# A change to a kernel

A Trainium2 kernel in raw Bass. Each change is traced through the code before it is run; then its result is given, and at the end why.

## The inputs

From the reference program:

~~~python
kernel_name = 'mk_xattn_ffn_d1_seqx_r8_5ab14e'
~~~

The reference program's inputs, by name, type and shape:

~~~text
x: float32 [4, 256, 256]
itok_BxS_13_99985: int32 [4, 256]
ctx_2048: float32 [4, 256, 256]
L0_ffn_gate_W_packed: int32 [2048, 128]
L0_ffn_gate_scales: float32 [2048, 8]
L0_ffn_up_W_packed: int32 [2048, 128]
L0_ffn_up_scales: float32 [2048, 8]
L0_ffn_down_W_packed: int32 [256, 1024]
L0_ffn_down_scales: float32 [256, 64]
~~~

## The kernel

This version passes the check below.

~~~python
import concourse.bass as bass
from concourse import mybir
from contextlib import ExitStack
P = 128
TOKENS, D = 1024, 256
TT = TOKENS // P
KT = D // P
CHUNK = 512
CT = CHUNK // P
E = 4
EF = E * 256
QI = E * KT
EI = 2 * QI
PER_EXPERT = 12500 // E
EPS = 1e-5
WARM_UP = 10
N = 2048
NT = N // P
NPAIR = NT // 2
BLOCK = 32
FP4_SHIFT = 64.0
EARLY = 2
LATE = NPAIR - EARLY
H_AT = {5: 2, 6: 3, 14: 4, 15: 5}
W_AT = {7: 0, 8: 1, 12: 2, 13: 3}
STATS_AT = {1: (1, 0), 2: (1, 1), 10: (2, 0), 11: (2, 1)}
NORM_AT = {3: (1, 0), 4: (1, 1), 12: (2, 0), 13: (2, 1)}
MASK_AT = {4: 4, 5: 5, 6: 6, 7: 7}
DECODE_AT = {5: 0, 9: 1}
def xattn_ffn(nc, x, tok, ctx_w, gate_w, gate_s, up_w, up_s, down_w, down_s, out):
    fp32, f32r, bf16 = mybir.dt.float32, mybir.dt.float32r, mybir.dt.bfloat16
    i32, u16, fp8 = mybir.dt.int32, mybir.dt.uint16, mybir.dt.float8e4
    ALU, ACT = mybir.AluOpType, mybir.ActivationFunctionType
    ds = bass.ds
    stack = ExitStack()
    with stack:
        def sb(name, shape, dt):
            return stack.enter_context(nc.sbuf_tensor(name, shape, dt))
        def sem(name):
            return stack.enter_context(nc.semaphore(name))
        x_sb = sb("x_sb", [P, TT, D], fp32)
        pick = sb("pick", [TT, TT, P], bf16)
        ident = sb("ident", [P, P], fp32)
        neg_half = sb("neg_half", [P, TT], fp32)
        zeros = sb("zeros", [P, CHUNK], bf16)
        warm = sb("warm", [1, 2], fp32)
        stats = sb("stats", [P, TT, 6], fp32)
        mean_var = sb("mean_var", [P, TT, 2], fp32)
        var = sb("var", [P, TT], fp32)
        rstd = sb("rstd", [P, TT], fp32)
        ctx_sb = sb("ctx_sb", [P, TT * D], fp32)
        def all_masks(words):
            return words.bitcast(bf16).rearrange("p (j e t) -> p j e t", j=CT, e=E)
        d_pk = sb("d_pk", [P, KT * N // 2], i32)
        words = CT * E * P // 2
        small = d_pk[0:TT, words:]
        tok_sb = small[:, 0:P]
        below = small[:, P:3 * P].bitcast(fp32).rearrange("j (k t) -> j k t", k=2)
        mask_row = small[:, 3 * P:5 * P].bitcast(bf16).rearrange("j (e t) -> j e t", e=E)
        mask = (all_masks(d_pk[:, 0:words]), all_masks(ctx_sb[:, 0:words]))
        outT_sb = ctx_sb[:, 0:KT * CHUNK].rearrange("p (h t) -> p h t", h=KT)
        h_sb = sb("h_sb", [P, CT, D], fp32)
        cT_hi = sb("cT_hi", [P, KT, EF], f32r)
        cT_lo = sb("cT_lo", [P, KT, EF], f32r)
        hT_hi = sb("hT_hi", [P, KT, TOKENS], f32r)
        hT_lo = sb("hT_lo", [P, KT, TOKENS], f32r)
        act_sb = sb("act_sb", [P, 2, CHUNK], fp32)
        prod_sb = sb("prod_sb", [P, 2, CHUNK], fp32)
        prod_hi = sb("prod_hi", [P, 2, CHUNK], f32r)
        prod_lo = sb("prod_lo", [P, 2, CHUNK], f32r)
        gu_pk = sb("gu_pk", [P, 2, NT * 128], i32)
        gu_sc = sb("gu_sc", [P, 2, NPAIR, 16], fp32)
        d_sc = sb("d_sc", [P, KT * N // BLOCK], fp32)
        d_scx = sb("d_scx", [P, KT, 128], fp32)
        code_hi = sb("code_hi", [P, 512], u16)
        code_lh = sb("code_lh", [P, 512], u16)
        code_mag = sb("code_mag", [P, 512], u16)
        code_sgn = sb("code_sgn", [P, 512], u16)
        gu_code = sb("gu_code", [P, 512], u16)
        d_code = sb("d_code", [P, 256], u16)
        gu_nat = sb("gu_nat", [P, 2, 2, D], fp32)
        d_nat = sb("d_nat", [P, KT, 2, P], fp32)
        wgu_hi = sb("wgu_hi", [P, 2, KT, N], f32r)
        wgu_lo = sb("wgu_lo", [P, 2, KT, N], f32r)
        wd_hi = sb("wd_hi", [P, NT * D], f32r)
        wd_lo = sb("wd_lo", [P, NT * D], f32r)
        bank = [stack.enter_context(nc.psum_tensor(f"bank{b}", [P, 512], fp32)) for b in range(8)]
        ps_z = bank[0:2]
        ps_y = (bank[4:6], bank[2:4])
        ps_gate, ps_up, ps_o = (bank[0], bank[2]), (bank[1], bank[3]), bank[4:6]
        ps_h, ps_w = bank[6], bank[7]
        ps_mask = bank[4:6] + bank[2:4] + bank[2:4] * 2
        ps_out = (bank[6], bank[7])
        s_tok = sem("s_tok")
        s_x, s_ctx = [sem("s_x0"), sem("s_x1"), sem("s_x2")], [sem("s_ctx0"), sem("s_ctx1")]
        s_gusc, s_dsc = sem("s_gusc"), sem("s_dsc")
        s_gupk, s_dpk = [sem("s_gupk0"), sem("s_gupk1")], sem("s_dpk")
        s_out = [sem(f"s_out{n}") for n in range(4)]
        warm_ok = sem("warm_ok")
        pick_ok, ident_ok, pow_ok = sem("pick_ok"), sem("ident_ok"), sem("pow_ok")
        scales_ok = sem("scales_ok")
        mask_step, mask_rows = sem("mask_step"), sem("mask_rows")
        mask_ps, mask_ok = sem("mask_ps"), sem("mask_ok")
        ln_step = sem("ln_step")
        var_ready = sem("var_ready")
        rstd_ready = sem("rstd_ready")
        cT_ps, cT_hi_ok, cT_lo_ok = sem("cT_ps"), sem("cT_hi_ok"), sem("cT_lo_ok")
        h_ready = sem("h_ready")
        h_ps, h_hi_ok, h_lo_ok = sem("h_ps"), sem("h_hi_ok"), sem("h_lo_ok")
        z_ready = sem("z_ready")
        silu_ready = sem("silu_ready")
        a_ready = sem("a_ready")
        am_ready = sem("am_ready")
        a_hi_ok, a_lo_ok = sem("a_hi_ok"), sem("a_lo_ok")
        y_done = sem("y_done")
        x1_ready = sem("x1_ready")
        gu_step, d_step = sem("gu_step"), sem("d_step")
        gu_codes, d_codes = sem("gu_codes"), sem("d_codes")
        gu_nat_ok, d_nat_ok = sem("gu_nat_ok"), sem("d_nat_ok")
        w_ps, w_hi_ok, w_lo_ok = sem("w_ps"), sem("w_hi_ok"), sem("w_lo_ok")
        gate_ready, up_ready = sem("gate_ready"), sem("up_ready")
        gelu_ready = sem("gelu_ready")
        inter_ready = sem("inter_ready")
        i_hi_ok, i_lo_ok = sem("i_hi_ok"), sem("i_lo_ok")
        o_ready = sem("o_ready")
        outT_ok = sem("outT_ok")
        out_ps = sem("out_ps")
        res_ready = sem("res_ready")
        def piece_gu_late(t, m):
            return 2 * EARLY + 3 * t + 1 + m
        def piece_d_early(t):
            return 2 * EARLY + 3 * t
        def piece_d_late(t):
            return 2 * EARLY + 2 * LATE + t
        def piece_d(t):
            return piece_d_early(t) if t < LATE else piece_d_late(t)
        def finished(batch, half):
            t0 = CT * (batch % 2)
            return slice(2 * half, 2 * half + 2) if batch == 0 else slice(t0, t0 + CT)
        x_v = x.rearrange("(j p) d -> p j d", p=P)
        out_v = out.rearrange("(j p) d -> p j d", p=P)
        chunk_cols = [slice(c * CHUNK, (c + 1) * CHUNK) for c in range(2)]
        block = stack.enter_context(nc.Block())
        @block.sync
        def _(sp):
            ctx_v = ctx_w.rearrange("(b p) c -> p b c", p=P)
            ctx_blocks = ctx_sb[:, :].rearrange("p (b c) -> p b c", b=TT)
            for half in range(2):
                tiles = slice(2 * half, 2 * half + 2)
                sp.dma_start(x_sb[:, tiles, :], x_v[:, tiles, :]).then_inc(s_x[half], 16)
            sp.dma_start(tok_sb[:, :], tok.rearrange("(j p) -> j p", p=P)).then_inc(s_tok, 16)
            for half in range(2):
                blocks = slice(CT * half, CT * half + CT)
                sp.dma_start(ctx_blocks[:, blocks, :], ctx_v[:, blocks, :]).then_inc(s_ctx[half], 16)
            sp.dma_start(x_sb[:, CT:TT, :], x_v[:, CT:TT, :]).then_inc(s_x[2], 16)
            for m, s in enumerate((gate_s, up_s)):
                sp.dma_start(gu_sc[:, m, :, :],
                             s.rearrange("(p g i) b -> p g (i b)", g=NPAIR, i=2)).then_inc(s_gusc, 16)
            sp.dma_start(d_sc[:, :].rearrange("p (h b) -> p h b", h=KT),
                         down_s.rearrange("(h p) b -> p h b", p=P)).then_inc(s_dsc, 16)
            for part in range(2):
                cols = slice(part * N // 2, (part + 1) * N // 2)
                for m, w in enumerate((gate_w, up_w)):
                    sp.dma_start(gu_pk[:, m, cols],
                                 w.rearrange("(p i) c -> p (i c)", i=NT)[:, cols]).then_inc(s_gupk[part], 16)
            sp.wait_ge(mask_ok, TT)
            sp.wait_ge(am_ready, QI)
            sp.dma_start(d_pk[:, :].rearrange("p (h c) -> p h c", h=KT),
                         down_w.rearrange("(h p) c -> p h c", p=P)).then_inc(s_dpk, 16)
            for n in range(4):
                sp.wait_ge(res_ready, n + 1)
                sp.dma_start(out_v[:, 2 * n:2 * n + 2, :], x_sb[:, 2 * n:2 * n + 2, :]).then_inc(s_out[n], 16)
            for n in range(4):
                sp.wait_ge(s_out[n], 16)
        @block.gpsimd
        def _(pool):
            nc.gpsimd.memset(zeros[:, :], 0.0).then_inc(warm_ok, 1)
            nc.gpsimd.memset(pick[:, :, :], 0.0).then_inc(pick_ok, 1)
            nc.gpsimd.memset(ident[:, :], 0.0).then_inc(ident_ok, 1)
            nc.gpsimd.memset(neg_half[:, :], -0.5).then_inc(pow_ok, 1)
            pool.wait_ge(pick_ok, 1)
            nc.gpsimd.affine_select(out=pick[:, :, :], in_=pick[:, :, :], compare_op=ALU.not_equal, fill=1.0,
                                    base=0, pattern=[[-1, TT], [0, P]], channel_multiplier=1).then_inc(pick_ok, 1)
            pool.wait_ge(ident_ok, 1)
            nc.gpsimd.affine_select(out=ident[:, :], in_=ident[:, :], compare_op=ALU.not_equal, fill=1.0,
                                    base=0, pattern=[[-1, P]], channel_multiplier=1).then_inc(ident_ok, 1)
            pool.wait_ge(pow_ok, 1)
            def inv_std(batch, half=1):
                pool.wait_ge(var_ready, half + 1 if batch == 0 else batch + 2)
                t = finished(batch, half)
                nc.gpsimd.tensor_tensor(rstd[:, t], var[:, t], neg_half[:, t], ALU.pow).then_inc(rstd_ready, 1)
            def masked(n):
                c, e = n // QI, n % QI // KT
                pool.wait_ge(a_ready, n + 1)
                if n % QI == 0:
                    pool.wait_ge(mask_ok, CT * (c + 1))
                item = prod_sb[:, n % 2, :].rearrange("p (j t) -> p j t", j=CT)
                nc.gpsimd.tensor_tensor(item, item, mask[c][:, :, e, :],
                                        ALU.mult).then_inc(am_ready, 1)
            def dequant_gu(g):
                pool.wait_ge(gu_codes, g + 1)
                for m in range(2):
                    nc.gpsimd.tensor_tensor(
                        gu_nat[:, m, :, :].rearrange("p i (b c) -> p (i b) c", c=BLOCK),
                        gu_code[:, 256 * m:256 * (m + 1)].bitcast(fp8).rearrange("p (b c) -> p b c", c=BLOCK),
                        gu_sc[:, m, g, :].unsqueeze(2).to_broadcast([P, 16, BLOCK]),
                        ALU.mult).then_inc(gu_nat_ok, 1)
            def dequant_d(g):
                pool.wait_ge(d_codes, g + 1)
                nc.gpsimd.tensor_tensor(
                    d_nat[:, :, :, :].rearrange("p h i q -> p h q i"),
                    d_code[:, :].bitcast(fp8).rearrange("p (h q i) -> p h q i", h=KT, i=2),
                    d_scx[:, :, :].unsqueeze(3).to_broadcast([P, KT, P, 2]),
                    ALU.mult).then_inc(d_nat_ok, 1)
            def lo_inter(n, u):
                pool.wait_ge(i_hi_ok, n + 1)
                nc.gpsimd.tensor_tensor(prod_lo[:, u, :], prod_sb[:, u, :], prod_hi[:, u, :].bitcast(fp32),
                                        ALU.subtract).then_inc(i_lo_ok, 1)
            inv_std(0, 0)
            inv_std(0, 1)
            masked(0)
            masked(1)
            masked(2)
            inv_std(1)
            pool.wait_ge(s_gusc, 32)
            nc.gpsimd.tensor_scalar(gu_sc[:, :, :, :].rearrange("p m g b -> p (m g b)"),
                                    gu_sc[:, :, :, :].rearrange("p m g b -> p (m g b)"),
                                    FP4_SHIFT, 1.0, ALU.mult, ALU.mult).then_inc(scales_ok, 1)
            pool.wait_ge(s_dsc, 16)
            nc.gpsimd.tensor_scalar(d_scx[:, :, :].rearrange("p h (b s) -> p (h b) s", s=2),
                                    d_sc[:, :].unsqueeze(2).to_broadcast([P, KT * N // BLOCK, 2]),
                                    FP4_SHIFT, 1.0, ALU.mult, ALU.mult).then_inc(scales_ok, 1)
            pool.wait_ge(scales_ok, 2)
            for n in range(3, EI):
                masked(n)
                if n in DECODE_AT:
                    dequant_gu(DECODE_AT[n])
                if n == 11:
                    inv_std(2)
            dequant_d(0)
            for t in range(NPAIR):
                if t < LATE:
                    dequant_gu(t + EARLY)
                lo_inter(2 * t, 0)
                if t + 1 < NPAIR:
                    dequant_d(t + 1)
                lo_inter(2 * t + 1, 1)
                if t == 1:
                    inv_std(3)
            with pool.Fori(NPAIR, 2 * NPAIR) as t:
                for u in range(2):
                    lo_inter(2 * t + u, u)
        def products(psum, terms, first=True, last=True):
            n = 0
            for w_hi, w_lo, m_hi, m_lo in terms:
                for w, m in ((w_hi, m_hi), (w_hi, m_lo), (w_lo, m_hi)):
                    mm = nc.tensor.matmul(psum, w, m, start=first and n == 0,
                                          stop=last and n == 3 * len(terms) - 1, skip_group_check=True)
                    n += 1
            return mm
        @block.tensor
        def _(pe):
            def spread_mask(j):
                if j >= CT:
                    pe.wait_ge(mask_ok, j - 1)
                nc.tensor.matmul(ps_mask[j][:, :], pick[:, j, :], mask_row[:, :, :],
                                 start=True, stop=True).then_inc(mask_ps, 1)
            def transpose_h(piece, psum, taken=None):
                pe.wait_ge(h_ready, CT * (piece // 2 + 1))
                if taken is not None:
                    pe.wait_ge(h_lo_ok, taken)
                for j in range(CT):
                    mm = nc.tensor.transpose(psum[:, j * P:(j + 1) * P],
                                             h_sb[:, j, piece % 2 * P:(piece % 2 + 1) * P], ident[:, :])
                mm.then_inc(h_ps, 1)
            def transpose_gu(g, m, piece):
                if piece:
                    pe.wait_ge(w_lo_ok, piece)
                pe.wait_ge(gu_nat_ok, 2 * g + m + 1)
                for kt in range(KT):
                    for i in range(2):
                        c = (2 * kt + i) * P
                        mm = nc.tensor.transpose(ps_w[:, c:c + P], gu_nat[:, m, i, kt * P:(kt + 1) * P],
                                                 ident[:, :])
                mm.then_inc(w_ps, 1)
            def transpose_d(g, piece):
                pe.wait_ge(w_lo_ok, piece)
                pe.wait_ge(d_nat_ok, g + 1)
                for i in range(2):
                    for hb in range(KT):
                        c = (2 * i + hb) * P
                        mm = nc.tensor.transpose(ps_w[:, c:c + P], d_nat[:, hb, i, :], ident[:, :])
                mm.then_inc(w_ps, 1)
            def expert_in(n):
                c, q = n // QI, n % QI
                if n >= 2:
                    pe.wait_ge(a_ready, n - 1)
                for kt in range(KT):
                    if n == 0:
                        pe.wait_ge(cT_lo_ok, kt + 1)
                    if q == 0:
                        pe.wait_ge(h_lo_ok, 2 * c + kt + 1)
                    mm = products(ps_z[n % 2][:, :],
                                  [(cT_hi[:, kt, q * P:(q + 1) * P], cT_lo[:, kt, q * P:(q + 1) * P],
                                    hT_hi[:, kt, chunk_cols[c]], hT_lo[:, kt, chunk_cols[c]])],
                                  first=kt == 0, last=kt == KT - 1)
                mm.then_inc(z_ready, 1)
            def expert_out(n):
                c, e, f = n // QI, n % QI // KT, n % KT
                pe.wait_ge(a_lo_ok, n + 1)
                for j in range(CT):
                    cols = slice(j * P, (j + 1) * P)
                    mm = products(ps_y[c][j // 2][:, j % 2 * D:(j % 2 + 1) * D],
                                  [(prod_hi[:, n % 2, cols], prod_lo[:, n % 2, cols],
                                    cT_hi[:, f, e * D:(e + 1) * D], cT_lo[:, f, e * D:(e + 1) * D])],
                                  first=n % QI == 0 and j % 2 == 0, last=n % QI == QI - 1)
                mm.then_inc(y_done, 1)
            def gate_up(n):
                c, i = n // NT, n % NT
                for m, (psum, ready) in enumerate(((ps_gate, gate_ready), (ps_up, up_ready))):
                    products(psum[n % 2][:, :],
                             [(wgu_hi[:, m, kt, i * P:(i + 1) * P], wgu_lo[:, m, kt, i * P:(i + 1) * P],
                               hT_hi[:, kt, chunk_cols[c]], hT_lo[:, kt, chunk_cols[c]]) for kt in range(KT)]
                             ).then_inc(ready, 1)
            def down(n):
                i, u = n % NT, n % 2
                w = [slice(i * D + hb * P, i * D + (hb + 1) * P) for hb in range(KT)]
                pe.wait_ge(i_hi_ok, n + 1)
                for hb in range(KT):
                    nc.tensor.matmul(ps_o[hb][:, :], wd_hi[:, w[hb]], prod_hi[:, u, :], start=i == 0, stop=False)
                    nc.tensor.matmul(ps_o[hb][:, :], wd_lo[:, w[hb]], prod_hi[:, u, :], start=False, stop=False)
                pe.wait_ge(i_lo_ok, n + 1)
                for hb in range(KT):
                    mm = nc.tensor.matmul(ps_o[hb][:, :], wd_hi[:, w[hb]], prod_lo[:, u, :], start=False,
                                          stop=i == NT - 1)
                    if i == NT - 1:
                        mm.then_inc(o_ready, 1)
            def transpose_out(c):
                pe.wait_ge(outT_ok, KT * (c + 1))
                for pair in range(2):
                    for j in range(2):
                        for hb in range(KT):
                            t = (2 * pair + j) * P
                            mm = nc.tensor.transpose(ps_out[pair][:, (2 * j + hb) * P:(2 * j + hb + 1) * P],
                                                     outT_sb[:, hb, t:t + P], ident[:, :])
                    mm.then_inc(out_ps, 1)
            pe.wait_ge(warm_ok, 1)
            for n in range(WARM_UP):
                nc.tensor.matmul(bank[6][:, :], zeros[:, 0:P], zeros[:, :], start=True, stop=True)
            pe.wait_ge(ident_ok, 2)
            def transpose_c(half):
                pe.wait_ge(s_ctx[half], 16)
                for kt in range(KT):
                    for b in range(4):
                        r = (4 * half + b) * D + kt * P
                        mm = nc.tensor.transpose(bank[2 * half + kt][:, b * P:(b + 1) * P],
                                                 ctx_sb[:, r:r + P], ident[:, :])
                    mm.then_inc(cT_ps, 1)
            transpose_c(0)
            pe.wait_ge(pick_ok, 2)
            pe.wait_ge(mask_rows, 1)
            for j in range(CT):
                spread_mask(j)
            for j in range(CT):
                pe.wait_ge(h_ready, j + 1)
                for kt, psum in enumerate((ps_h, ps_w)):
                    mm = nc.tensor.transpose(psum[:, j * P:(j + 1) * P],
                                             h_sb[:, j, kt * P:(kt + 1) * P], ident[:, :])
                    if j == CT - 1:
                        mm.then_inc(h_ps, 1)
            expert_in(0)
            pe.wait_ge(mask_ok, CT)
            transpose_c(1)
            expert_in(1)
            for n in range(2, EI):
                if n == QI // 2:
                    pe.wait_ge(cT_lo_ok, 4)
                expert_in(n)
                expert_out(n - 2)
                if n in MASK_AT:
                    if n == min(MASK_AT):
                        pe.wait_ge(cT_lo_ok, 4)
                    spread_mask(MASK_AT[n])
                if n in H_AT:
                    transpose_h(H_AT[n], ps_h, taken=H_AT[n])
                if n in W_AT:
                    transpose_gu(W_AT[n] // 2, W_AT[n] % 2, W_AT[n])
            expert_out(EI - 2)
            pe.wait_ge(h_lo_ok, 6)
            pe.wait_ge(w_lo_ok, 2)
            pe.wait_ge(a_ready, EI)
            for t in range(NPAIR):
                if t > 0:
                    pe.wait_ge(w_lo_ok, 2 * (t + 1) if t < EARLY else piece_gu_late(t - EARLY, 1) + 1)
                gate_up(2 * t)
                if t == 0:
                    expert_out(EI - 1)
                transpose_d(t, piece_d(t))
                if t > 0:
                    down(2 * t - 1)
                if t == 0:
                    pe.wait_ge(x1_ready, 4)
                if t == NPAIR - 1:
                    transpose_h(6, ps_h)
                    pe.wait_ge(w_lo_ok, piece_d(t) + 1)
                    transpose_h(7, ps_w)
                gate_up(2 * t + 1)
                if t < LATE:
                    transpose_gu(t + EARLY, 0, piece_gu_late(t, 0))
                else:
                    pe.wait_ge(w_lo_ok, piece_d(t) + 1)
                down(2 * t)
                if t < LATE:
                    transpose_gu(t + EARLY, 1, piece_gu_late(t, 1))
            pe.wait_ge(h_lo_ok, 8)
            for n in range(NT, 2 * NT):
                gate_up(n)
                if n == NT + 1:
                    transpose_out(0)
                down(n - 1)
            down(2 * NT - 1)
            transpose_out(1)
        @block.scalar
        def _(act):
            def hi_part(dst, src):
                return nc.scalar.activation(dst, src, ACT.Copy)
            def take_mask(j):
                act.wait_ge(mask_ps, j + 1)
                nc.scalar.copy(mask[j // CT][:, j % CT, :, :].rearrange("p e t -> p (e t)"),
                               ps_mask[j][:, :]).then_inc(mask_ok, 1)
            def hi_h(piece, psum):
                act.wait_ge(h_ps, piece + 1)
                hi_part(hT_hi[:, piece % 2, chunk_cols[piece // 2 % 2]], psum[:, :]).then_inc(h_hi_ok, 1)
            def silu(n):
                act.wait_ge(z_ready, n + 1)
                nc.scalar.activation(act_sb[:, n % 2, :], ps_z[n % 2][:, :], ACT.Silu).then_inc(silu_ready, 1)
            def hi_a(n):
                act.wait_ge(am_ready, n + 1)
                if n >= 2:
                    act.wait_ge(y_done, n - 1)
                hi_part(prod_hi[:, n % 2, :], prod_sb[:, n % 2, :]).then_inc(a_hi_ok, 1)
            def hi_gu(g, m, piece):
                act.wait_ge(w_ps, piece + 1)
                hi_part(wgu_hi[:, m, :, ds(g * D, D)],
                        ps_w[:, :].rearrange("p (k n) -> p k n", k=KT)).then_inc(w_hi_ok, 1)
            def hi_d(g, piece):
                act.wait_ge(w_ps, piece + 1)
                hi_part(wd_hi[:, ds(g * 2 * D, 2 * D)], ps_w[:, :]).then_inc(w_hi_ok, 1)
            def gelu(n, u):
                act.wait_ge(gate_ready, n + 1)
                nc.scalar.activation(act_sb[:, u, :], ps_gate[u][:, :],
                                     ACT.Gelu_apprx_tanh).then_inc(gelu_ready, 1)
            def hi_inter(n, u):
                act.wait_ge(inter_ready, n + 1)
                hi_part(prod_hi[:, u, :], prod_sb[:, u, :]).then_inc(i_hi_ok, 1)
            def take_out(c):
                act.wait_ge(o_ready, KT * c + 1)
                nc.scalar.copy(outT_sb[:, 0, :], ps_o[0][:, :]).then_inc(outT_ok, 1)
            act.wait_ge(pow_ok, 1)
            nc.scalar.activation(warm[:, 0:1], neg_half[0:1, 0:1], ACT.Silu)
            def hi_c(half, kt):
                act.wait_ge(cT_ps, 2 * half + kt + 1)
                hi_part(cT_hi[:, kt, half * 512:half * 512 + 512], bank[2 * half + kt][:, :]).then_inc(cT_hi_ok, 1)
            hi_c(0, 0)
            hi_c(0, 1)
            hi_h(0, ps_h)
            hi_h(1, ps_w)
            for j in range(CT):
                take_mask(j)
            silu(0)
            hi_c(1, 0)
            silu(1)
            hi_a(0)
            hi_c(1, 1)
            for n in range(2, EI):
                silu(n)
                hi_a(n - 1)
                if n in MASK_AT:
                    take_mask(MASK_AT[n])
                if n in H_AT:
                    hi_h(H_AT[n], ps_h)
                if n in W_AT:
                    hi_gu(W_AT[n] // 2, W_AT[n] % 2, W_AT[n])
            hi_a(EI - 1)
            nc.scalar.activation(warm[:, 1:2], neg_half[0:1, 0:1], ACT.Gelu_apprx_tanh)
            def chunk0_pair(t, early, last=False):
                gelu(2 * t, 0)
                hi_d(t, piece_d_early(t) if early else piece_d_late(t))
                hi_inter(2 * t, 0)
                if last:
                    hi_h(6, ps_h)
                    hi_h(7, ps_w)
                gelu(2 * t + 1, 1)
                if early:
                    hi_gu(t + EARLY, 0, piece_gu_late(t, 0))
                hi_inter(2 * t + 1, 1)
                if early:
                    hi_gu(t + EARLY, 1, piece_gu_late(t, 1))
            with act.Fori(0, LATE) as t:
                chunk0_pair(t, True)
            with act.Fori(LATE, NPAIR - 1) as t:
                chunk0_pair(t, False)
            chunk0_pair(NPAIR - 1, False, last=True)
            gelu(NT, 0)
            hi_inter(NT, 0)
            take_out(0)
            gelu(NT + 1, 1)
            hi_inter(NT + 1, 1)
            with act.Fori(NPAIR + 1, 2 * NPAIR) as t:
                for u in range(2):
                    gelu(2 * t + u, u)
                    hi_inter(2 * t + u, u)
            take_out(1)
        @block.vector
        def _(dve):
            tt, ts, stt = nc.vector.tensor_tensor, nc.vector.tensor_scalar, nc.vector.scalar_tensor_tensor
            def lo_part(dst, src, hi):
                return tt(dst, src, hi.bitcast(fp32), ALU.subtract)
            def ln_stats(batch, half):
                t0, base = CT * (batch % 2), 8 * batch
                for j in range(t0 + 2 * half, t0 + 2 * half + 2):
                    nc.vector.bn_stats(stats[:, j, :], x_sb[:, j, :]).then_inc(ln_step, 1)
                dve.wait_ge(ln_step, base + 4 * half + 2)
                for j in range(t0 + 2 * half, t0 + 2 * half + 2):
                    nc.vector.bn_aggr(mean_var[:, j, :], stats[:, j, :]).then_inc(ln_step, 1)
                if batch == 0 or half == 1:
                    dve.wait_ge(ln_step, base + 4 * half + 4)
                    tiles = finished(batch, half)
                    ts(var[:, tiles], mean_var[:, tiles, 1], EPS, None, ALU.add).then_inc(var_ready, 1)
            def normalise(batch, half):
                dve.wait_ge(rstd_ready, half + 1 if batch == 0 else batch + 2)
                for k in (2 * half, 2 * half + 1):
                    j = CT * (batch % 2) + k
                    ts(h_sb[:, k, :], x_sb[:, j, :], mean_var[:, j, 0:1], rstd[:, j:j + 1],
                       ALU.subtract, ALU.mult).then_inc(h_ready, 1)
            def lo_h(piece, psum):
                dve.wait_ge(h_hi_ok, piece + 1)
                kt, cols = piece % 2, chunk_cols[piece // 2 % 2]
                lo_part(hT_lo[:, kt, cols], psum[:, :], hT_hi[:, kt, cols]).then_inc(h_lo_ok, 1)
            def gated(n):
                if n >= 2:
                    dve.wait_ge(a_lo_ok, n - 1)
                dve.wait_ge(silu_ready, n + 1)
                tt(prod_sb[:, n % 2, :], act_sb[:, n % 2, :], ps_z[n % 2][:, :], ALU.mult).then_inc(a_ready, 1)
            def lo_a(n):
                dve.wait_ge(a_hi_ok, n + 1)
                lo_part(prod_lo[:, n % 2, :], prod_sb[:, n % 2, :], prod_hi[:, n % 2, :]).then_inc(a_lo_ok, 1)
            def residual1(c, pair):
                dve.wait_ge(y_done, QI * (c + 1))
                tiles = slice(CT * c + 2 * pair, CT * c + 2 * pair + 2)
                tt(x_sb[:, tiles, :], x_sb[:, tiles, :],
                   ps_y[c][pair][:, :].rearrange("p (j d) -> p j d", j=2), ALU.add).then_inc(x1_ready, 1)
            def decode(pk, n, shape, out_code, step, done, g):
                def v(tensor):
                    return tensor[:, 0:n].rearrange(shape[0], **shape[1])
                nib_hi, nib = v(code_hi), v(code_lh)
                shl, land, lor = ALU.logical_shift_left, ALU.bitwise_and, ALU.bitwise_or
                ts(nib_hi, pk, 4, 0x0f00, shl, land).then_inc(step, 1)
                dve.wait_ge(step, 4 * g + 1)
                stt(nib, pk, 0x000f, nib_hi, land, lor).then_inc(step, 1)
                dve.wait_ge(step, 4 * g + 2)
                ts(code_mag[:, 0:n], code_lh[:, 0:n], 2, 0x1c1c, shl, land).then_inc(step, 1)
                ts(code_sgn[:, 0:n], code_lh[:, 0:n], 4, 0x8080, shl, land).then_inc(step, 1)
                dve.wait_ge(step, 4 * g + 4)
                tt(out_code, code_mag[:, 0:n], code_sgn[:, 0:n], lor).then_inc(done, 1)
            gu_half = gu_pk[:, :, :].bitcast(u16).rearrange("p m (g c two) -> p m g c two", g=NPAIR, two=2)
            d_half = d_pk[:, :].bitcast(u16).rearrange("p (h q g two) -> p h g q two", h=KT, g=NPAIR, two=2)
            def decode_gu(g):
                decode(gu_half[:, :, ds(g, 1), :, 0], 512, ("p (m o c) -> p m o c", dict(m=2, o=1)),
                       gu_code[:, :], gu_step, gu_codes, g)
            def decode_d(g):
                decode(d_half[:, :, ds(g, 1), :, 0], 256, ("p (h o q) -> p h o q", dict(h=KT, o=1)),
                       d_code[:, :], d_step, d_codes, g)
            def lo_gu(g, m, piece):
                dve.wait_ge(w_hi_ok, piece + 1)
                cols = ds(g * D, D)
                lo_part(wgu_lo[:, m, :, cols], ps_w[:, :].rearrange("p (k n) -> p k n", k=KT),
                        wgu_hi[:, m, :, cols]).then_inc(w_lo_ok, 1)
            def lo_d(g, piece):
                dve.wait_ge(w_hi_ok, piece + 1)
                cols = ds(g * 2 * D, 2 * D)
                lo_part(wd_lo[:, cols], ps_w[:, :], wd_hi[:, cols]).then_inc(w_lo_ok, 1)
            for half in range(2):
                dve.wait_ge(s_x[half], 16)
                ln_stats(0, half)
            dve.wait_ge(s_tok, 16)
            for k in range(2):
                ts(below[:, k, :], tok_sb[:, :], float((k + 2) * PER_EXPERT), None,
                   ALU.is_lt).then_inc(mask_step, 1)
            ts(mask_row[:, 0, :], tok_sb[:, :], float(PER_EXPERT), None, ALU.is_lt)
            ts(mask_row[:, 3, :], tok_sb[:, :], float(3 * PER_EXPERT), None, ALU.is_ge)
            normalise(0, 0)
            normalise(0, 1)
            dve.wait_ge(mask_step, 2)
            for k in range(2):
                op = stt(mask_row[:, k + 1, :], tok_sb[:, :], float((k + 1) * PER_EXPERT), below[:, k, :],
                         ALU.is_ge, ALU.mult)
            op.then_inc(mask_rows, 1)
            def lo_c(half, kt):
                dve.wait_ge(cT_hi_ok, 2 * half + kt + 1)
                cols = slice(half * 512, half * 512 + 512)
                lo_part(cT_lo[:, kt, cols], bank[2 * half + kt][:, :], cT_hi[:, kt, cols]).then_inc(cT_lo_ok, 1)
            for kt in range(KT):
                lo_c(0, kt)
                lo_h(kt, (ps_h, ps_w)[kt])
            gated(0)
            lo_c(1, 0)
            dve.wait_ge(s_x[2], 16)
            dve.wait_ge(s_gupk[0], 32)
            for n in range(1, EI):
                gated(n)
                lo_a(n - 1)
                if n == 1:
                    lo_c(1, 1)
                if n in H_AT:
                    lo_h(H_AT[n], ps_h)
                if n in W_AT:
                    lo_gu(W_AT[n] // 2, W_AT[n] % 2, W_AT[n])
                if n in DECODE_AT:
                    decode_gu(DECODE_AT[n])
                if n in (9, 10):
                    residual1(0, n - 9)
                if n == 10:
                    dve.wait_ge(x1_ready, 2)
                if n in STATS_AT:
                    ln_stats(*STATS_AT[n])
                if n in NORM_AT:
                    normalise(*NORM_AT[n])
            dve.wait_ge(s_dpk, 16)
            decode_d(0)
            lo_a(EI - 1)
            dve.wait_ge(s_gupk[1], 32)
            def multiply(n, u):
                dve.wait_ge(gelu_ready, n + 1)
                dve.wait_ge(up_ready, n + 1)
                tt(prod_sb[:, u, :], act_sb[:, u, :], ps_up[u][:, :], ALU.mult).then_inc(inter_ready, 1)
            def chunk0_pair(t, early, first=False, last=False):
                if early:
                    decode_gu(t + EARLY)
                multiply(2 * t, 0)
                if first:
                    residual1(1, 0)
                    residual1(1, 1)
                lo_d(t, piece_d_early(t) if early else piece_d_late(t))
                if not last:
                    decode_d(t + 1)
                else:
                    lo_h(6, ps_h)
                    lo_h(7, ps_w)
                multiply(2 * t + 1, 1)
                if early:
                    lo_gu(t + EARLY, 0, piece_gu_late(t, 0))
                    lo_gu(t + EARLY, 1, piece_gu_late(t, 1))
            chunk0_pair(0, True, first=True)
            chunk0_pair(1, True)
            dve.wait_ge(x1_ready, 4)
            ln_stats(3, 0)
            ln_stats(3, 1)
            chunk0_pair(2, True)
            normalise(3, 0)
            normalise(3, 1)
            with dve.Fori(3, LATE) as t:
                chunk0_pair(t, True)
            with dve.Fori(LATE, NPAIR - 1) as t:
                chunk0_pair(t, False)
            chunk0_pair(NPAIR - 1, False, last=True)
            def take_out(c):
                dve.wait_ge(o_ready, KT * c + 2)
                nc.vector.tensor_copy(outT_sb[:, 1, :], ps_o[1][:, :]).then_inc(outT_ok, 1)
            def residual2(c):
                for pair in range(2):
                    n = 2 * c + pair
                    tiles = slice(2 * n, 2 * n + 2)
                    dve.wait_ge(out_ps, n + 1)
                    tt(x_sb[:, tiles, :], x_sb[:, tiles, :],
                       ps_out[pair][:, :].rearrange("p (j h) -> p j h", j=2), ALU.add).then_inc(res_ready, 1)
            multiply(NT, 0)
            take_out(0)
            multiply(NT + 1, 1)
            residual2(0)
            with dve.Fori(NPAIR + 1, 2 * NPAIR) as t:
                for u in range(2):
                    multiply(2 * t + u, u)
            take_out(1)
            residual2(1)
_IN = [("x", (TOKENS, D), "float32"), ("itok_BxS_13_99985", (TOKENS,), "int32"), ("ctx_2048", (EF, D), "float32"),
       ("L0_ffn_gate_W_packed", (N, D // 2), "int32"), ("L0_ffn_gate_scales", (N, D // BLOCK), "float32"),
       ("L0_ffn_up_W_packed", (N, D // 2), "int32"), ("L0_ffn_up_scales", (N, D // BLOCK), "float32"),
       ("L0_ffn_down_W_packed", (D, N // 2), "int32"), ("L0_ffn_down_scales", (D, N // BLOCK), "float32")]
def kernel(**inputs):
    import numpy as np
    import concourse.bacc as bacc
    from concourse.bass_utils import run_bass_kernel_spmd
    nc = bacc.Bacc("TRN2", target_bir_lowering=False, num_devices=1)
    arrays, args = {}, []
    for name, shape, dtype in _IN:
        a = np.ascontiguousarray(inputs[name]).reshape(shape)
        arrays[f"in_{name}"] = a
        args.append(nc.dram_tensor(f"in_{name}", a.shape, mybir.dt.from_np(a.dtype), kind="ExternalInput").ap())
    args.append(nc.dram_tensor("out_x", (TOKENS, D), mybir.dt.float32, kind="ExternalOutput").ap())
    xattn_ffn(nc, *args)
    result = run_bass_kernel_spmd(nc, [arrays], core_ids=[0])
    return result.results[0]["out_x"].reshape(4, 256, 256)
~~~

## The check

Each version is built for the chip and then run in the instruction-level simulator with its race detector on. The run must end, and the outputs must be finite and agree with the reference within bounds. A version can fail by a data race, a semaphore race, a deadlock, NaN or inf, wrong values, a read of memory that it has not written, or a refusal by the build. The simulator fills memory that was never written with NaN and refuses most reads of bytes that still belong to an earlier tile. The race detector takes semaphore waits and drains, with what follows from them, as order. Queue order serves between TensorE's matmuls and transposes, except in the row-tile case below; on another engine it does not order a compute instruction's write after an earlier compute instruction's read, whatever the distance. It also counts as data races, when nothing orders them, two engines on one PSUM bank and 32-partition quadrant, reads included; two matmuls from different row tiles of one tiling mode into one bank and quadrant; and two Pool instructions in which different Q7 cores both read or both write the same 16 partitions, the cores being counted from each operand's start partition. A wait on an engine's compute instruction covers its earlier compute instructions. Most reads of SBUF or PSUM bytes last written under another tensor's name are refused, padding included.

## Change 1, to the kernel above

~~~diff
--- before.py
+++ after.py
@@ -39,10 +39,8 @@
         def sem(name):
             return stack.enter_context(nc.semaphore(name))
         x_sb = sb("x_sb", [P, TT, D], fp32)
-        pick = sb("pick", [TT, TT, P], bf16)
         ident = sb("ident", [P, P], fp32)
         neg_half = sb("neg_half", [P, TT], fp32)
-        zeros = sb("zeros", [P, CHUNK], bf16)
         warm = sb("warm", [1, 2], fp32)
         stats = sb("stats", [P, TT, 6], fp32)
         mean_var = sb("mean_var", [P, TT, 2], fp32)
@@ -54,20 +52,21 @@
         d_pk = sb("d_pk", [P, KT * N // 2], i32)
         words = CT * E * P // 2
         small = d_pk[0:TT, words:]
-        tok_sb = small[:, 0:P]
-        below = small[:, P:3 * P].bitcast(fp32).rearrange("j (k t) -> j k t", k=2)
-        mask_row = small[:, 3 * P:5 * P].bitcast(bf16).rearrange("j (e t) -> j e t", e=E)
+        below = small[:, 0:2 * P].bitcast(fp32).rearrange("j (k t) -> j k t", k=2)
+        mask_row = small[:, 2 * P:4 * P].bitcast(bf16).rearrange("j (e t) -> j e t", e=E)
+        pick = small[:, 4 * P:8 * P].bitcast(bf16).rearrange("k (j t) -> k j t", j=TT)
         mask = (all_masks(d_pk[:, 0:words]), all_masks(ctx_sb[:, 0:words]))
         outT_sb = ctx_sb[:, 0:KT * CHUNK].rearrange("p (h t) -> p h t", h=KT)
         h_sb = sb("h_sb", [P, CT, D], fp32)
+        zeros = h_sb[:, 0, :].bitcast(bf16)
         cT_hi = sb("cT_hi", [P, KT, EF], f32r)
         cT_lo = sb("cT_lo", [P, KT, EF], f32r)
         hT_hi = sb("hT_hi", [P, KT, TOKENS], f32r)
         hT_lo = sb("hT_lo", [P, KT, TOKENS], f32r)
         act_sb = sb("act_sb", [P, 2, CHUNK], fp32)
-        prod_sb = sb("prod_sb", [P, 2, CHUNK], fp32)
-        prod_hi = sb("prod_hi", [P, 2, CHUNK], f32r)
-        prod_lo = sb("prod_lo", [P, 2, CHUNK], f32r)
+        prod_sb = [sb("prod0", [P, CHUNK], fp32), sb("prod1", [P, CHUNK], fp32), None]
+        prod_hi = sb("prod_hi", [P, 3, CHUNK], f32r)
+        prod_lo = sb("prod_lo", [P, 3, CHUNK], f32r)
         gu_pk = sb("gu_pk", [P, 2, NT * 128], i32)
         gu_sc = sb("gu_sc", [P, 2, NPAIR, 16], fp32)
         d_sc = sb("d_sc", [P, KT * N // BLOCK], fp32)
@@ -79,7 +78,9 @@
         gu_code = sb("gu_code", [P, 512], u16)
         d_code = sb("d_code", [P, 256], u16)
         gu_nat = sb("gu_nat", [P, 2, 2, D], fp32)
+        tok_sb = gu_nat[0:TT, 0, 0, 0:P].bitcast(i32)
         d_nat = sb("d_nat", [P, KT, 2, P], fp32)
+        prod_sb[2] = d_nat[:, :, :, :].rearrange("p h i n -> p (h i n)")
         wgu_hi = sb("wgu_hi", [P, 2, KT, N], f32r)
         wgu_lo = sb("wgu_lo", [P, 2, KT, N], f32r)
         wd_hi = sb("wd_hi", [P, NT * D], f32r)
@@ -194,7 +195,7 @@
                 pool.wait_ge(a_ready, n + 1)
                 if n % QI == 0:
                     pool.wait_ge(mask_ok, CT * (c + 1))
-                item = prod_sb[:, n % 2, :].rearrange("p (j t) -> p j t", j=CT)
+                item = prod_sb[n % 3][:, :].rearrange("p (j t) -> p j t", j=CT)
                 nc.gpsimd.tensor_tensor(item, item, mask[c][:, :, e, :],
                                         ALU.mult).then_inc(am_ready, 1)
             def dequant_gu(g):
@@ -214,7 +215,7 @@
                     ALU.mult).then_inc(d_nat_ok, 1)
             def lo_inter(n, u):
                 pool.wait_ge(i_hi_ok, n + 1)
-                nc.gpsimd.tensor_tensor(prod_lo[:, u, :], prod_sb[:, u, :], prod_hi[:, u, :].bitcast(fp32),
+                nc.gpsimd.tensor_tensor(prod_lo[:, 1 - u, :], prod_sb[1 - u][:, :], prod_hi[:, 1 - u, :].bitcast(fp32),
                                         ALU.subtract).then_inc(i_lo_ok, 1)
             inv_std(0, 0)
             inv_std(0, 1)
@@ -311,7 +312,7 @@
                 for j in range(CT):
                     cols = slice(j * P, (j + 1) * P)
                     mm = products(ps_y[c][j // 2][:, j % 2 * D:(j % 2 + 1) * D],
-                                  [(prod_hi[:, n % 2, cols], prod_lo[:, n % 2, cols],
+                                  [(prod_hi[:, n % 3, cols], prod_lo[:, n % 3, cols],
                                     cT_hi[:, f, e * D:(e + 1) * D], cT_lo[:, f, e * D:(e + 1) * D])],
                                   first=n % QI == 0 and j % 2 == 0, last=n % QI == QI - 1)
                 mm.then_inc(y_done, 1)
@@ -323,7 +324,7 @@
                                hT_hi[:, kt, chunk_cols[c]], hT_lo[:, kt, chunk_cols[c]]) for kt in range(KT)]
                              ).then_inc(ready, 1)
             def down(n):
-                i, u = n % NT, n % 2
+                i, u = n % NT, 1 - n % 2
                 w = [slice(i * D + hb * P, i * D + (hb + 1) * P) for hb in range(KT)]
                 pe.wait_ge(i_hi_ok, n + 1)
                 for hb in range(KT):
@@ -357,10 +358,6 @@
                                                  ctx_sb[:, r:r + P], ident[:, :])
                     mm.then_inc(cT_ps, 1)
             transpose_c(0)
-            pe.wait_ge(pick_ok, 2)
-            pe.wait_ge(mask_rows, 1)
-            for j in range(CT):
-                spread_mask(j)
             for j in range(CT):
                 pe.wait_ge(h_ready, j + 1)
                 for kt, psum in enumerate((ps_h, ps_w)):
@@ -368,6 +365,10 @@
                                              h_sb[:, j, kt * P:(kt + 1) * P], ident[:, :])
                     if j == CT - 1:
                         mm.then_inc(h_ps, 1)
+            pe.wait_ge(pick_ok, 2)
+            pe.wait_ge(mask_rows, 1)
+            for j in range(CT):
+                spread_mask(j)
             expert_in(0)
             pe.wait_ge(mask_ok, CT)
             transpose_c(1)
@@ -376,7 +377,8 @@
                 if n == QI // 2:
                     pe.wait_ge(cT_lo_ok, 4)
                 expert_in(n)
-                expert_out(n - 2)
+                if n >= 3:
+                    expert_out(n - 3)
                 if n in MASK_AT:
                     if n == min(MASK_AT):
                         pe.wait_ge(cT_lo_ok, 4)
@@ -385,7 +387,8 @@
                     transpose_h(H_AT[n], ps_h, taken=H_AT[n])
                 if n in W_AT:
                     transpose_gu(W_AT[n] // 2, W_AT[n] % 2, W_AT[n])
-            expert_out(EI - 2)
+            for n in range(EI - 3, EI):
+                expert_out(n)
             pe.wait_ge(h_lo_ok, 6)
             pe.wait_ge(w_lo_ok, 2)
             pe.wait_ge(a_ready, EI)
@@ -393,8 +396,6 @@
                 if t > 0:
                     pe.wait_ge(w_lo_ok, 2 * (t + 1) if t < EARLY else piece_gu_late(t - EARLY, 1) + 1)
                 gate_up(2 * t)
-                if t == 0:
-                    expert_out(EI - 1)
                 transpose_d(t, piece_d(t))
                 if t > 0:
                     down(2 * t - 1)
@@ -436,9 +437,9 @@
                 nc.scalar.activation(act_sb[:, n % 2, :], ps_z[n % 2][:, :], ACT.Silu).then_inc(silu_ready, 1)
             def hi_a(n):
                 act.wait_ge(am_ready, n + 1)
-                if n >= 2:
-                    act.wait_ge(y_done, n - 1)
-                hi_part(prod_hi[:, n % 2, :], prod_sb[:, n % 2, :]).then_inc(a_hi_ok, 1)
+                if n >= 3:
+                    act.wait_ge(y_done, n - 2)
+                hi_part(prod_hi[:, n % 3, :], prod_sb[n % 3][:, :]).then_inc(a_hi_ok, 1)
             def hi_gu(g, m, piece):
                 act.wait_ge(w_ps, piece + 1)
                 hi_part(wgu_hi[:, m, :, ds(g * D, D)],
@@ -452,7 +453,7 @@
                                      ACT.Gelu_apprx_tanh).then_inc(gelu_ready, 1)
             def hi_inter(n, u):
                 act.wait_ge(inter_ready, n + 1)
-                hi_part(prod_hi[:, u, :], prod_sb[:, u, :]).then_inc(i_hi_ok, 1)
+                hi_part(prod_hi[:, 1 - u, :], prod_sb[1 - u][:, :]).then_inc(i_hi_ok, 1)
             def take_out(c):
                 act.wait_ge(o_ready, KT * c + 1)
                 nc.scalar.copy(outT_sb[:, 0, :], ps_o[0][:, :]).then_inc(outT_ok, 1)
@@ -538,13 +539,13 @@
                 kt, cols = piece % 2, chunk_cols[piece // 2 % 2]
                 lo_part(hT_lo[:, kt, cols], psum[:, :], hT_hi[:, kt, cols]).then_inc(h_lo_ok, 1)
             def gated(n):
-                if n >= 2:
-                    dve.wait_ge(a_lo_ok, n - 1)
+                if n >= 3:
+                    dve.wait_ge(a_lo_ok, n - 2)
                 dve.wait_ge(silu_ready, n + 1)
-                tt(prod_sb[:, n % 2, :], act_sb[:, n % 2, :], ps_z[n % 2][:, :], ALU.mult).then_inc(a_ready, 1)
+                tt(prod_sb[n % 3][:, :], act_sb[:, n % 2, :], ps_z[n % 2][:, :], ALU.mult).then_inc(a_ready, 1)
             def lo_a(n):
                 dve.wait_ge(a_hi_ok, n + 1)
-                lo_part(prod_lo[:, n % 2, :], prod_sb[:, n % 2, :], prod_hi[:, n % 2, :]).then_inc(a_lo_ok, 1)
+                lo_part(prod_lo[:, n % 3, :], prod_sb[n % 3][:, :], prod_hi[:, n % 3, :]).then_inc(a_lo_ok, 1)
             def residual1(c, pair):
                 dve.wait_ge(y_done, QI * (c + 1))
                 tiles = slice(CT * c + 2 * pair, CT * c + 2 * pair + 2)
@@ -633,14 +634,14 @@
             def multiply(n, u):
                 dve.wait_ge(gelu_ready, n + 1)
                 dve.wait_ge(up_ready, n + 1)
-                tt(prod_sb[:, u, :], act_sb[:, u, :], ps_up[u][:, :], ALU.mult).then_inc(inter_ready, 1)
+                tt(prod_sb[1 - u][:, :], act_sb[:, u, :], ps_up[u][:, :], ALU.mult).then_inc(inter_ready, 1)
             def chunk0_pair(t, early, first=False, last=False):
+                if first:
+                    residual1(1, 0)
+                    residual1(1, 1)
                 if early:
                     decode_gu(t + EARLY)
                 multiply(2 * t, 0)
-                if first:
-                    residual1(1, 0)
-                    residual1(1, 1)
                 lo_d(t, piece_d_early(t) if early else piece_d_late(t))
                 if not last:
                     decode_d(t + 1)
~~~

### Trace

1. The hunks, in order.
- `pick` and `zeros` lose their own tensors.
- `tok_sb` leaves `small`. `below`, `mask_row` and `pick` now share `small` inside `d_pk`.
- `zeros` becomes `h_sb[:, 0, :].bitcast(bf16)`.
- `prod_sb` becomes a list of three, and `prod_hi`/`prod_lo` get three slots.
- `tok_sb` becomes a view of `gu_nat`, and `prod_sb[2]` a view of `d_nat`.
- `masked`, `expert_out`, `hi_a`, `gated` and `lo_a` index by `n % 3`, with the waits on `y_done` and `a_lo_ok` one looser.
- `lo_inter`, `down`, `hi_inter` and `multiply` use slot `1 - u`.
- The four first `spread_mask` calls move behind the h transposes.
- `expert_out` lags by 3, and the last three run before the FFN loop.
- `residual1(1, *)` moves ahead of `decode_gu` and `multiply`.

2. Shapes of the views. `words` = 4·4·128/2 = 1024 and `d_pk` has 2048 words, so `small` has 1024.
- `below` takes words 0-255, which is 2·128 fp32. `mask_row` takes 256-511, which is 512 bf16. `pick` takes 512-1023, which is 1024 bf16 = 8·128. They are disjoint and end exactly at the edge.
- `zeros` is 256 fp32 read as 512 bf16, as the matmul needs.
- `tok_sb` is [8, 128] of 4 bytes.
- `prod_sb[2]` is 2·2·128 = 512 fp32.
- Every view keeps its parent's name. Space changes little: three 2 KiB slots are added while `pick` and `zeros` (3 KiB) go.

3. `pick` against the `down_w` DMA. Could the load overwrite it while it is still read? The last reader is `spread_mask(7)`. ACT copies its result and increments `mask_ok` to 8, and SP runs `sp.wait_ge(mask_ok, TT)`. `take_mask` for chunk 0 writes only words 0-1023 of `d_pk`, outside `small`. Those two lines close it.

4. `tok_sb` in `gu_nat`. DVE reads it in the four `ts` compares and the two `stt` ops. The first overwrite is `dequant_gu(0)`, behind `pool.wait_ge(gu_codes, g + 1)`. That count comes from `decode_gu(0)` at DVE n = 5, later than all token reads, so the wait covers them.

5. `zeros` in `h_sb`.
- The writer is Pool's first memset, which increments `warm_ok`. The readers are the ten PE matmuls `nc.tensor.matmul(bank[6][:, :], zeros[:, 0:P], zeros[:, :], ...)`, after `pe.wait_ge(warm_ok, 1)`.
- The next writer of those bytes is DVE in `normalise(0, 0)` with k = 0: `ts(h_sb[:, k, :], x_sb[:, j, :], ...)`. What makes DVE wait for the matmul reads?
- DVE's waits up to that write are `s_x[0]` ≥ 16, `ln_step` ≥ 2 and 4, `s_x[1]` ≥ 16, `ln_step` ≥ 6 and 8, `s_tok` ≥ 16 and `rstd_ready` ≥ 1.
- The DMA semaphores come from SP's loads, which SP issues with no earlier wait. `ln_step` is DVE's own. `rstd_ready` comes from `inv_std(0, 0)` on Pool, whose predecessors are its own memsets and selects plus `var_ready` from DVE.

6. Could a PE signal arrive through another engine? The warm-up matmuls carry no `then_inc`. The first PE increment is `cT_ps` in `transpose_c(0)`, and only ACT's `hi_c` waits for it. DVE first waits on ACT's answer in `lo_c`, after both normalise calls. Pool waits on nothing from PE before `inv_std(0, 0)`. No path runs from the matmuls to the DVE write.

7. So the matmul reads of `h_sb[:, 0, :]` and the DVE write to it are unordered, a write after read across engines. The memset itself is ordered before the DVE write through `rstd_ready`, and before the reads through `warm_ok`. The only open pair is matmul read against DVE write. The bank 6 result is discarded, since `ps_h` is rewritten by the transposes, so values would not show it. The engine overview page of the Trainium skill says that engines run in parallel and synchronize only through semaphores, so likely timing gives no order.

8. Three-slot rotation.
- `gated(3)` writes slot 0 and waits `a_lo_ok` ≥ 1, which covers `lo_a(0)` and, through its `a_hi_ok` wait, `hi_a(0)`.
- `hi_a(3)` waits `y_done` ≥ 1, so `expert_out(0)` has read slot 0. `lo_a(3)` follows `a_hi_ok` ≥ 4.
- For n = 15, `gated` waits `a_lo_ok` ≥ 13 and `hi_a` waits `y_done` ≥ 13, from `expert_out(12)`, again slot 0. The rotation is consistent.

9. `d_nat` as slot 2. Its last use is n = 14. `lo_a(14)` and `hi_a(14)` precede `decode_d(0)`, and `dequant_d(0)` waits `d_codes` ≥ 1. Ordered.

10. Does the larger lag block `residual1(0, 0)` at DVE n = 9? It needs `y_done` ≥ 8, from `expert_out(7)`, now in PE trip 10. That trip first runs `expert_in(10)`, needing `a_ready` ≥ 9 from `gated(8)`, already past. `expert_out(7)` needs `a_lo_ok` ≥ 8 from `lo_a(7)` in DVE trip 8. ACT's `hi_a(8)` needs only `y_done` ≥ 6. No cycle.

11. FFN hand-over.
- `expert_out(13)` to `expert_out(15)` precede `gate_up(0)`. `residual1(1, *)` needs `y_done` = 16, met before the loop.
- `multiply(0, 0)` writes slot 1, last used by n = 13. `multiply(1, 1)` writes slot 0 after waits on `up_ready`, behind `expert_out(15)`'s `a_lo_ok` ≥ 16.
- `hi_inter` and `down` both use `1 - u`, matching `lo_inter`.
- Odd gate banks 2 and 3 stay behind `pe.wait_ge(x1_ready, 4)`.

12. Moved mask matmuls. Banks 4, 5, 2 and 3 are free then, and `transpose_c(1)` still waits `mask_ok` ≥ 4. ACT takes h before masks, which fits the new PE order.

13. Weighing. The views are legal, the slot rotation and the lag hold, and no cycle appears. The one open pair is the warm-up matmuls' read of `zeros` against the write in `normalise(0, 0)`, missing an order on every schedule. The forecast is that the race detector reports it near the kernel's start, ahead of any value check.

Verdict before the run: it fails with a data race (chance of passing: 4 in 100).

### Result

The version failed with a data race.

~~~text
RaceCondition: Single-core race (core 0)
WRITE(h_sb) without proper synchronization with prior op READ(h_sb) which is PE instruction #10, but this WRITE is only synchronized with PE instructions through #0.
Prior Instruction I-245 :  PE Matmult out=[dt.float32@bank6_set:[[512, 128], [1, 512]]] in=[dt.bfloat16@h_sb_set:[[2048, 128], [1, 512]], dt.bfloat16@h_sb_set:[[2048, 128], [1, 128]]] start_tensor_calc=True stop_tensor_calc=True tile_size=(128, 128) tile_position=(0, 0) 
Current Instruction I-1737 : DVE TensorScalarPtr wait:S[rstd_ready]>=1 out=[dt.float32@h_sb_set:[[1024, 128], [1, 256]]] in=[dt.float32@x_sb_set:[[2048, 128], [1, 256]], dt.float32@mean_var_set:[[16, 128], [1, 1]], dt.float32@rstd_set:[[8, 128], [1, 1]]] op0=AluOpType.subtract reverse0=False op1=AluOpType.mult reverse1=False apply_transpose=False is_tensor_scalar_addr=False is_scalar_tensor_tensor=False is_tensor_tensor_scan=False negate_second_output=False  update:S[h_ready]++1
~~~

## Trying a fix

Steps 5 to 7 found this fault. I-245 is the warm-up matmul reading `zeros` in `h_sb`, PE instruction #10. I-1737 is `normalise(0, 0)` at k = 0: its `rstd_ready` wait covers PE only through #0. A repair can signal the last warm-up matmul to DVE.

~~~diff
--- before.py
+++ after.py
@@ -348,5 +348,6 @@
             pe.wait_ge(warm_ok, 1)
             for n in range(WARM_UP):
-                nc.tensor.matmul(bank[6][:, :], zeros[:, 0:P], zeros[:, :], start=True, stop=True)
+                mm = nc.tensor.matmul(bank[6][:, :], zeros[:, 0:P], zeros[:, :], start=True, stop=True)
+            mm.then_inc(warm_ok, 1)
             pe.wait_ge(ident_ok, 2)
             def transpose_c(half):
@@ -591,4 +592,5 @@
             ts(mask_row[:, 0, :], tok_sb[:, :], float(PER_EXPERT), None, ALU.is_lt)
             ts(mask_row[:, 3, :], tok_sb[:, :], float(3 * PER_EXPERT), None, ALU.is_ge)
+            dve.wait_ge(warm_ok, 2)
             normalise(0, 0)
             normalise(0, 1)
~~~

Count 2 of `warm_ok` needs both the memset and the last of the ten matmuls, so the DVE write follows every read of `zeros`. PE increments only after its own wait for 1, so that wait stays safe. The warm-up needs nothing from DVE, so no cycle forms. The remaining risk is a second fault hidden behind this early one; the slot rotation, the `d_nat` and `gu_nat` views and the FFN hand-over recount as ordered. Chance of passing: 88 in 100.

The patched version passed the check.

The run confirms that the second `warm_ok` increment and the DVE wait close the race, and shows no second fault; the patched version was not run on a chip. The patch cures the fault. It gives up the overlap of the warm-ups with the normalise calls, and leaves the change whole. Pool could instead wait for `warm_ok` ≥ 2 before `inv_std(0, 0)`, passing the order on through `rstd_ready`; no run tested that.

## Why change 1 failed

The deciding rule comes from the check: a write after another engine's read needs semaphore waits or drains between them, with what follows from them. Before the change `zeros` had its own tensor, which nothing wrote after the memset, so the warm-up matmuls needed no `then_inc`.

On a chip (not run) the code shows no harm to the output. The late read could only spoil bank 6, all 512 columns of which the h transposes rewrite before `hi_h(0, ps_h)` reads them, and the DVE data in `h_sb` is not touched by a read.

The trace in hindsight. The forecast before the first run was right. Steps 5 and 6 decided it: the listed DVE waits and the missing path from PE.

Step 2 is false in "three 2 KiB slots are added". Only `prod_hi` and `prod_lo` gain a slot, two of 2 KiB, since the third `prod_sb` is a view of `d_nat`. The net growth is 4 KiB less 3 KiB, that is 1 KiB.

The patched version keeps `zeros` in `h_sb`, the three-slot rotation, the `d_nat` and `gu_nat` views, `pick` in `small`, the lag of 3 and the moved mask matmuls, so the doubts in steps 3, 4 and 8 to 12 are settled for this check.

To carry over. When a scratch operand is folded into a live buffer, find the buffer's next writer and follow its waits back to the last reader of the scratch data. Where another engine or a DMA writes those bytes next, matmuls that signal nothing, such as warm-ups, need on that path an increment on the last of them or a later PE increment, one on a compute instruction or on or behind a drain.
